# Pacing of the late embedding-row gathers on the Pool queue with extra semaphore waits

A Trainium2 kernel in raw Bass, reviewed for correctness before it was run.

## The reference

~~~python
import numpy as np
import jax
import jax.numpy as jnp
def _softmax(x, axis=-1):
    return jax.nn.softmax(x, axis=axis)
def _gelu(x):
    return jax.nn.gelu(x, approximate=True)
def _silu(x):
    return jax.nn.silu(x)
def _sigmoid(x):
    return jax.nn.sigmoid(x)
def _layernorm(x, axis=-1, eps=1e-05):
    m = jnp.mean(x, axis=axis, keepdims=True)
    v = jnp.var(x, axis=axis, keepdims=True)
    return (x - m) / jnp.sqrt(v + eps)
def _scatter_add(tgt, idx, src, axis=0):
    return tgt.at[idx].add(src)
def _segment_sum(src, seg, n):
    return jax.ops.segment_sum(src, seg, n)
kernel_name = 'mk_dlrm_tower_d1_rec_r8_5bc315'
def setup_inputs(seed: int=0):
    np.random.seed(seed)
    _w = jnp.asarray
    def _rec_inputs():
        import jax
        import jax.numpy as jnp
        _tk = jax.random.key(seed)
        ids = jnp.stack([jax.random.randint(jax.random.fold_in(_tk, 200 + f), (512,), 0, v, jnp.int32) for f, v in enumerate([12500, 1000, 1250, 12500, 125000, 1250, 12500, 12500, 1250, 1000, 1000, 1000, 1250, 1250, 1250, 1000, 1250, 12500, 1250, 1250, 1250, 1000, 1000, 1250, 1250, 1000])], axis=1)
        tbl_0 = 0.05 * jax.random.normal(jax.random.fold_in(_tk, 500 + 0), (12500, 128), jnp.float32)
        tbl_1 = 0.05 * jax.random.normal(jax.random.fold_in(_tk, 500 + 1), (1000, 128), jnp.float32)
        tbl_2 = 0.05 * jax.random.normal(jax.random.fold_in(_tk, 500 + 2), (1250, 128), jnp.float32)
        tbl_3 = 0.05 * jax.random.normal(jax.random.fold_in(_tk, 500 + 3), (12500, 128), jnp.float32)
        tbl_4 = 0.05 * jax.random.normal(jax.random.fold_in(_tk, 500 + 4), (125000, 128), jnp.float32)
        tbl_5 = 0.05 * jax.random.normal(jax.random.fold_in(_tk, 500 + 5), (1250, 128), jnp.float32)
        tbl_6 = 0.05 * jax.random.normal(jax.random.fold_in(_tk, 500 + 6), (12500, 128), jnp.float32)
        tbl_7 = 0.05 * jax.random.normal(jax.random.fold_in(_tk, 500 + 7), (12500, 128), jnp.float32)
        tbl_8 = 0.05 * jax.random.normal(jax.random.fold_in(_tk, 500 + 8), (1250, 128), jnp.float32)
        tbl_9 = 0.05 * jax.random.normal(jax.random.fold_in(_tk, 500 + 9), (1000, 128), jnp.float32)
        tbl_10 = 0.05 * jax.random.normal(jax.random.fold_in(_tk, 500 + 10), (1000, 128), jnp.float32)
        tbl_11 = 0.05 * jax.random.normal(jax.random.fold_in(_tk, 500 + 11), (1000, 128), jnp.float32)
        tbl_12 = 0.05 * jax.random.normal(jax.random.fold_in(_tk, 500 + 12), (1250, 128), jnp.float32)
        tbl_13 = 0.05 * jax.random.normal(jax.random.fold_in(_tk, 500 + 13), (1250, 128), jnp.float32)
        tbl_14 = 0.05 * jax.random.normal(jax.random.fold_in(_tk, 500 + 14), (1250, 128), jnp.float32)
        tbl_15 = 0.05 * jax.random.normal(jax.random.fold_in(_tk, 500 + 15), (1000, 128), jnp.float32)
        tbl_16 = 0.05 * jax.random.normal(jax.random.fold_in(_tk, 500 + 16), (1250, 128), jnp.float32)
        tbl_17 = 0.05 * jax.random.normal(jax.random.fold_in(_tk, 500 + 17), (12500, 128), jnp.float32)
        tbl_18 = 0.05 * jax.random.normal(jax.random.fold_in(_tk, 500 + 18), (1250, 128), jnp.float32)
        tbl_19 = 0.05 * jax.random.normal(jax.random.fold_in(_tk, 500 + 19), (1250, 128), jnp.float32)
        tbl_20 = 0.05 * jax.random.normal(jax.random.fold_in(_tk, 500 + 20), (1250, 128), jnp.float32)
        tbl_21 = 0.05 * jax.random.normal(jax.random.fold_in(_tk, 500 + 21), (1000, 128), jnp.float32)
        tbl_22 = 0.05 * jax.random.normal(jax.random.fold_in(_tk, 500 + 22), (1000, 128), jnp.float32)
        tbl_23 = 0.05 * jax.random.normal(jax.random.fold_in(_tk, 500 + 23), (1250, 128), jnp.float32)
        tbl_24 = 0.05 * jax.random.normal(jax.random.fold_in(_tk, 500 + 24), (1250, 128), jnp.float32)
        tbl_25 = 0.05 * jax.random.normal(jax.random.fold_in(_tk, 500 + 25), (1000, 128), jnp.float32)
        _rk = jax.random.fold_in(_tk, 7)
        r_dense_features = -0.000520686 + 1.00062 * jax.random.normal(jax.random.fold_in(_rk, 101), (512, 128), jnp.float32)
        W_top1 = 0.0405887 * jax.random.normal(jax.random.fold_in(_tk, 801), (607, 512), jnp.float32)
        W_top2 = 0.0441942 * jax.random.normal(jax.random.fold_in(_tk, 802), (512, 256), jnp.float32)
        W_top3 = 0.0625 * jax.random.normal(jax.random.fold_in(_tk, 803), (256, 1), jnp.float32)
        b_top1 = jnp.zeros((512,), jnp.float32)
        b_top2 = jnp.zeros((256,), jnp.float32)
        return (r_dense_features, ids, tbl_0, tbl_1, tbl_2, tbl_3, tbl_4, tbl_5, tbl_6, tbl_7, tbl_8, tbl_9, tbl_10, tbl_11, tbl_12, tbl_13, tbl_14, tbl_15, tbl_16, tbl_17, tbl_18, tbl_19, tbl_20, tbl_21, tbl_22, tbl_23, tbl_24, tbl_25, W_top1, b_top1, W_top2, b_top2, W_top3)
    r_dense_features, ids, tbl_0, tbl_1, tbl_2, tbl_3, tbl_4, tbl_5, tbl_6, tbl_7, tbl_8, tbl_9, tbl_10, tbl_11, tbl_12, tbl_13, tbl_14, tbl_15, tbl_16, tbl_17, tbl_18, tbl_19, tbl_20, tbl_21, tbl_22, tbl_23, tbl_24, tbl_25, W_top1, b_top1, W_top2, b_top2, W_top3 = _rec_inputs()
    def _L0_rec_setup():
        import jax, jax.numpy as jnp
        import numpy as np
        NUM_SPARSE = 26
        EMBED_DIM = 128
        BATCH = 2048
        key = jax.random.key(seed)
        k1, k2 = jax.random.split(key)
        dense_features = jax.random.normal(k1, (BATCH, EMBED_DIM), dtype=jnp.float32)
        sparse_features = jax.random.normal(k2, (BATCH, NUM_SPARSE, EMBED_DIM), dtype=jnp.float32)
        return {'dense_features': dense_features, 'sparse_features': sparse_features}
    _L0_rec_all = _L0_rec_setup()
    _L0_rec_in = {k: v for k, v in _L0_rec_all.items() if k in ()}
    del _L0_rec_all
    return {'r_dense_features': r_dense_features, 'ids': ids, 'tbl_0': tbl_0, 'tbl_1': tbl_1, 'tbl_2': tbl_2, 'tbl_3': tbl_3, 'tbl_4': tbl_4, 'tbl_5': tbl_5, 'tbl_6': tbl_6, 'tbl_7': tbl_7, 'tbl_8': tbl_8, 'tbl_9': tbl_9, 'tbl_10': tbl_10, 'tbl_11': tbl_11, 'tbl_12': tbl_12, 'tbl_13': tbl_13, 'tbl_14': tbl_14, 'tbl_15': tbl_15, 'tbl_16': tbl_16, 'tbl_17': tbl_17, 'tbl_18': tbl_18, 'tbl_19': tbl_19, 'tbl_20': tbl_20, 'tbl_21': tbl_21, 'tbl_22': tbl_22, 'tbl_23': tbl_23, 'tbl_24': tbl_24, 'tbl_25': tbl_25, 'W_top1': W_top1, 'b_top1': b_top1, 'W_top2': W_top2, 'b_top2': b_top2, 'W_top3': W_top3}
def reference(r_dense_features, ids, tbl_0, tbl_1, tbl_2, tbl_3, tbl_4, tbl_5, tbl_6, tbl_7, tbl_8, tbl_9, tbl_10, tbl_11, tbl_12, tbl_13, tbl_14, tbl_15, tbl_16, tbl_17, tbl_18, tbl_19, tbl_20, tbl_21, tbl_22, tbl_23, tbl_24, tbl_25, W_top1, b_top1, W_top2, b_top2, W_top3):
    import jax
    import jax.numpy as jnp
    def _L0_rec_ref(dense_features, sparse_features):
        import jax, jax.numpy as jnp
        import numpy as np
        NUM_SPARSE = 26
        EMBED_DIM = 128
        BATCH = 2048
        F = NUM_SPARSE + 1
        combined = jnp.concatenate([dense_features[:, None, :], sparse_features], axis=1)
        interactions = jnp.einsum('bfd,bgd->bfg', combined, combined)
        iu, ju = jnp.triu_indices(F, k=1)
        interactions_flat = interactions[:, iu, ju]
        return jnp.concatenate([dense_features, interactions_flat], axis=1)
    e = jnp.stack([tbl_0[ids[:, 0]], tbl_1[ids[:, 1]], tbl_2[ids[:, 2]], tbl_3[ids[:, 3]], tbl_4[ids[:, 4]], tbl_5[ids[:, 5]], tbl_6[ids[:, 6]], tbl_7[ids[:, 7]], tbl_8[ids[:, 8]], tbl_9[ids[:, 9]], tbl_10[ids[:, 10]], tbl_11[ids[:, 11]], tbl_12[ids[:, 12]], tbl_13[ids[:, 13]], tbl_14[ids[:, 14]], tbl_15[ids[:, 15]], tbl_16[ids[:, 16]], tbl_17[ids[:, 17]], tbl_18[ids[:, 18]], tbl_19[ids[:, 19]], tbl_20[ids[:, 20]], tbl_21[ids[:, 21]], tbl_22[ids[:, 22]], tbl_23[ids[:, 23]], tbl_24[ids[:, 24]], tbl_25[ids[:, 25]]], axis=1)
    z = _L0_rec_ref(r_dense_features, e)
    z = z.reshape(z.shape[0], -1)
    h = jnp.concatenate([z, r_dense_features], axis=1)
    h = jnp.maximum(h @ W_top1 + b_top1, 0.0)
    h = jnp.maximum(h @ W_top2 + b_top2, 0.0)
    y = h @ W_top3
    return y
_drawn_inputs = setup_inputs
def setup_inputs(seed=0):
    import zlib
    import numpy as np
    out = dict(_drawn_inputs(seed))
    spreads = {'b_top1': (0.0, 0.1), 'b_top2': (0.0, 0.1)}
    factors = {}
    for name, (base, spread) in spreads.items():
        noise = np.random.default_rng([zlib.crc32(name.encode()), seed]).standard_normal(out[name].shape)
        drawn = base * np.exp(spread * noise) if base else spread * noise
        out[name] = jnp.asarray(drawn.astype(out[name].dtype))
    for name, factor in factors.items():
        out[name] = (out[name] * factor).astype(out[name].dtype)
    return out
~~~

## The kernel before

This version passed the check below.

~~~python
import concourse.bass as bass
from concourse import mybir
from contextlib import ExitStack
F32 = mybir.dt.float32
F32R = mybir.dt.float32r
I32 = mybir.dt.int32
ACT = mybir.ActivationFunctionType
ALU = mybir.AluOpType
P = 128
B = 512
TILES = B // P
ROWS = [12500, 1000, 1250, 12500, 125000, 1250, 12500, 12500, 1250, 1000, 1000, 1000, 1250,
        1250, 1250, 1000, 1250, 12500, 1250, 1250, 1250, 1000, 1000, 1250, 1250, 1000]
NTAB = len(ROWS)
NF = NTAB + 1
SLOTS = 32
ONE_HOT = [1, 9, 10, 11, 15, 21, 22, 2, 5, 8, 12]
GATHERED = [f for f in range(NTAB) if f not in ONE_HOT]
KP = 125
CHUNKS = [ROWS[f] // KP for f in ONE_HOT]
MAXC = max(CHUNKS)
CHUNK0 = [sum(CHUNKS[:i]) for i in range(len(ONE_HOT) + 1)]
NOH, NG = len(ONE_HOT), len(GATHERED)
SLOT_FEATURE = [0] + [f + 1 for f in GATHERED] + [f + 1 for f in ONE_HOT]
GROUP = 4
GROUPS = [list(range(a, min(a + GROUP, NG))) for a in range(0, NG, GROUP)]
NGR = len(GROUPS)
NG_COL = NF - 1
QUADS = P // 32
Q = P // QUADS
CHUNK_Q = 8
NCH = Q // CHUNK_Q
BLOCKS = [(0, 4), (4, 4), (8, 4), (12, 4), (16, 4), (20, 2), (22, 2), (24, 1), (25, 1)]
BLOCK_OFF = [sum(n * (NF - 1 - g) for g, n in BLOCKS[:i]) for i in range(len(BLOCKS) + 1)]
NPAIR = BLOCK_OFF[-1] + 1
KT = NPAIR // P
assert KT * P == NPAIR
BANKS2 = [[0], [1], [2], [3], [4], [5, 6], [7, 8]]
NB2 = len(BANKS2)
HALVES, HB, HQ = 2, B // 2, 2 * Q
H1, H2 = 512, 256
N1, N2 = H1 // P, H2 // P
K1 = KT + 1
OH_RING, IDS_RING, IDS_BANKS = 10, 3, 4
IDS_AHEAD = 2
W1_LO = [(0, 3), (1, 0)]
WARM_UP, STAY_WARM = 6, 5
SPLIT_P = 112
def pair_rows_of_w1():
    rows = []
    for g0, n in BLOCKS:
        for g in range(g0, g0 + n):
            for f in range(g0 + 1, NF):
                if f <= g:
                    rows.append(None)
                    continue
                i, j = sorted((SLOT_FEATURE[g], SLOT_FEATURE[f]))
                rows.append(P + i * NF - i * (i + 1) // 2 + (j - i - 1))
    return rows
ACT_CHUNK = [(i, c) for i in range(NOH) for c in ((7,) if CHUNKS[i] == 8 else (5, 9))]
DVE_CHUNK = [(i, c) for i in range(NOH) for c in range(CHUNKS[i]) if (i, c) not in ACT_CHUNK]
def chunks_made(chunks, i):
    return len([k for k in chunks if k[0] <= i])
PIECES = [[(0, 4), (4, CHUNKS[0])]] + [[(0, c)] for c in CHUNKS[1:]]
def pieces_split(i, c=None):
    return sum(len(p) for p in PIECES[:i]) + len([p for p in PIECES[i] if c is None or p[0] <= c])
ALL_GROUPS = [(t, g) for t in range(TILES) for g in range(NGR)]
FIRST_TABLE = 2
EARLY = ALL_GROUPS[:NOH - FIRST_TABLE - 1]
def early_groups(i):
    return EARLY[i - FIRST_TABLE:i - FIRST_TABLE + 1] if i >= FIRST_TABLE else []
REST = {t: [(t, g) for g in range(NGR) if (t, g) not in EARLY] for t in range(TILES)}
BESIDE_GRAM = {0: REST[1][:NCH], 1: [REST[2][0], None, REST[2][1]],
               2: [REST[3][0], None, REST[3][1]], 3: []}
AFTER_PAIRS, AFTER_TURN, AFTER_LAYER1 = REST[2][2:3], REST[2][3:4], REST[2][4:]
AFTER_LAYER2, AFTER_LAYER3, LAST_GROUPS = REST[3][2:3], REST[3][3:4], REST[3][4:]
BEFORE_GRAM = {0: REST[0], 1: REST[1][NCH:], 2: AFTER_LAYER1, 3: LAST_GROUPS}
def gram_groups(t):
    return [("group", *k) for k in BEFORE_GRAM[t] + BESIDE_GRAM[t] if k]
def turn_fills(h):
    return [("turn", h, k) for k in range(KT)]
LOOK_ORDER = [("dense",)] + [("group", *k) for k in EARLY] + gram_groups(0) + gram_groups(1)
LOOK_ORDER += [("group", *k) for k in AFTER_PAIRS] + turn_fills(0) + [("group", *k) for k in AFTER_TURN]
LOOK_ORDER += gram_groups(2) + [("layer2", 0, n) for n in range(N2)]
LOOK_ORDER += [("group", *k) for k in AFTER_LAYER2 + AFTER_LAYER3]
LOOK_ORDER += gram_groups(3) + turn_fills(1) + [("layer2", 1, n) for n in range(N2)]
LOOK = {what: n for n, what in enumerate(LOOK_ORDER)}
assert all(("group", *k) in LOOK for k in ALL_GROUPS)
def look_on_act(what):
    return what[0] == "layer2" or (what[0] == "group" and what[2] % 2 == 1)
LOOK_ACT = [w for w in LOOK_ORDER if look_on_act(w)]
LOOK_DVE = [w for w in LOOK_ORDER if not look_on_act(w)]
LATE_ORDER = [("table", i) for i in range(NOH)]
for _h in range(HALVES):
    LATE_ORDER += [("layer1", _h, 0), ("layer1", _h, 1)]
LATE_ORDER += [("layer3", HALVES - 1)]
LATE = {what: n for n, what in enumerate(LATE_ORDER)}
def late_on_act(what):
    return what[0] == "table"
LATE_ACT = [w for w in LATE_ORDER if late_on_act(w)]
LATE_DVE = [w for w in LATE_ORDER if not late_on_act(w)]
PAIR_BANKS = 4
Y0_BANK = PAIR_BANKS - 1
PAIR_NEED = [max(k for k in range(NB2) if BLOCK_OFF[BANKS2[k][0]] < (kt + 1) * P) for kt in range(KT)]
ROWS_OUT = 3 * 32 + NF
def build(nc, dense, ids_rows, ids_hot, tables, w1, w2, b2, w3, out):
    with ExitStack() as ctx:
        def sb(name, shape, dt=F32):
            return ctx.enter_context(nc.sbuf_tensor(name, shape, dt))
        def sem(name):
            return ctx.enter_context(nc.semaphore(name))
        idx = sb("idx", [P, TILES, NTAB], I32)
        ids = sb("ids", [P, IDS_RING, B])
        warm = sb("warm", [P, 1])
        row0 = {c: sb(f"row_of_partition_{c}", [P, c]) for c in sorted(set(CHUNKS))}
        x_rows = sb("x_rows", [P, TILES, P])
        e_rows = sb("e_rows", [P, 2, NG, P])
        table = sb("table", [P, 2, MAXC, P])
        table_hi = sb("table_hi", [P, 2, MAXC, P], F32R)
        table_lo = sb("table_lo", [P, 2, MAXC, P], F32R)
        onehot = sb("onehot", [P, OH_RING, B], F32R)
        distance = sb("distance", [P, 2, B])
        eT = sb("eT", [P, B, SLOTS])
        x_hi = sb("x_hi", [P, B], F32R)
        x_lo = sb("x_lo", [P, B], F32R)
        dots = sb("dots", [P, NG_COL, HQ])
        pair_rows = sb("pair_rows", [HQ, QUADS, NPAIR])
        pT_hi = sb("pT_hi", [P, KT, HB], F32R)
        pT_lo = sb("pT_lo", [P, KT, HB], F32R)
        w1_raw = sb("w1_raw", [P, K1 + 1, H1])
        w1_hi = sb("w1_hi", [P, K1, H1], F32R)
        w1_lo = sb("w1_lo", [P, K1, H1], F32R)
        ids_in_sb = dots[0:NOH, 0:B // HQ, :].rearrange("i a b -> i (a b)").bitcast(I32)
        pick = w1_hi[0:NOH, 0:3, :].rearrange("k a b -> k (a b)")[:, 0:NOH * P].rearrange("k (i p) -> k i p", p=P)
        ids_rounded = w1_hi[0:NOH, 3, :]
        w2_raw = sb("w2_raw", [P, N1, H2])
        w2_hi = sb("w2_hi", [P, N1, H2], F32R)
        w2_lo = sb("w2_lo", [P, N1, H2], F32R)
        w3_sb = sb("w3_sb", [P, N2])
        b2_sb = sb("b2_sb", [P, N2])
        h1_hi = onehot[:, 0:2, :].rearrange("p a (k b) -> p (a k) b", b=HB)
        h1_lo = onehot[:, 2:4, :].rearrange("p a (k b) -> p (a k) b", b=HB)
        h2 = sb("h2", [P, N2, HB])
        y = table[0:1, 1, 0:B // P, :].rearrange("p c d -> p (c d)")
        ident = sb("ident", [P, P])
        one_col = sb("one_col", [P, P])
        look = ctx.enter_context(nc.psum_tensor("look", [P, 2, B], F32))
        gram = ctx.enter_context(nc.psum_tensor("gram", [P, 2, CHUNK_Q, P], F32))
        late = ctx.enter_context(nc.psum_tensor("late", [P, 2, B], F32))
        idx_in = sem("idx_in")
        ids_in = sem("ids_in")
        pick_ready = sem("pick_ready")
        ids_rounded_ready = sem("ids_rounded_ready")
        ids_full = sem("ids_full")
        ids0_ready = sem("ids0_ready")
        ids_ready = sem("ids_ready")
        table0_in = [sem(f"table0_in{k}") for k in range(2)]
        table_in = [sem(f"table_in{k}") for k in range(2)]
        x_in = sem("x_in")
        w_in = sem("w_in")
        rows_in = [[sem(f"rows_in{t}_{g}") for g in range(NGR)] for t in range(TILES)]
        y_out = sem("y_out")
        ident_ready = sem("ident_ready")
        row0_ready = sem("row0_ready")
        pads_ready = sem("pads_ready")
        bias_one = sem("bias_one")
        hi_ready = sem("hi_ready")
        lo_ready = sem("lo_ready")
        distance_ready = sem("distance_ready")
        pair_full = sem("pair_full")
        pair_act = sem("pair_act")
        pair_dve = sem("pair_dve")
        onehot_act = sem("onehot_act")
        onehot_dve = sem("onehot_dve")
        onehot_used = sem("onehot_used")
        look_full = sem("look_full")
        look_act = sem("look_act")
        look_dve = sem("look_dve")
        x_hi_ready = sem("x_hi_ready")
        w_sum = sem("w_sum")
        w_hi = sem("w_hi")
        w_lo = sem("w_lo")
        gram_full = sem("gram_full")
        dots_act = sem("dots_act")
        dots_dve = sem("dots_dve")
        y0_full = sem("y0_full")
        late_full = sem("late_full")
        late_act = sem("late_act")
        late_dve = sem("late_dve")
        pT_hi_ready = sem("pT_hi_ready")
        h1_hi_ready = sem("h1_hi_ready")
        block = ctx.enter_context(nc.Block())
        def wait_look_done(eng, what):
            if look_on_act(what):
                eng.wait_ge(look_act, LOOK_ACT.index(what) + 1)
            else:
                eng.wait_ge(look_dve, LOOK_DVE.index(what) + 1)
        def wait_look_full(eng, what):
            eng.wait_ge(look_full, LOOK[what] + 1)
        def wait_late_done(eng, what):
            if late_on_act(what):
                eng.wait_ge(late_act, LATE_ACT.index(what) + 1)
            else:
                eng.wait_ge(late_dve, LATE_DVE.index(what) + 1)
        def wait_pairs_done(eng, h, k):
            fills = h * NB2 + k + 1
            odd = h * (NB2 // 2) + (k + 1) // 2
            eng.wait_ge(pair_act, fills - odd)
            if odd:
                eng.wait_ge(pair_dve, odd)
        def wait_late_full(eng, what):
            eng.wait_ge(late_full, LATE[what] + 1)
        def wait_onehot_free(eng, free):
            if free < 0:
                return
            k = max(a for a in range(NOH) if CHUNK0[a] <= free)
            if free == CHUNK0[k + 1] - 1:
                wait_late_full(eng, ("table", k))
            else:
                eng.wait_ge(onehot_used, free + 1 - k)
        @block.sync
        def _(sp):
            def load_table(i):
                c = CHUNKS[i]
                if i >= 2:
                    sp.wait_ge(lo_ready, pieces_split(i - 2))
                rows = tables[ONE_HOT[i]].rearrange("(p c) d -> p c d", c=c)
                for lo, hi in ((0, SPLIT_P), (SPLIT_P, KP)):
                    sp.dma_start(table[lo:hi, i % 2, 0:c, :], rows[lo:hi, :, :]).then_inc(table_in[i % 2], 16)
            sp.dma_start(ids_in_sb[:, :], ids_hot).then_inc(ids_in, 16)
            for k, (a, c) in enumerate(PIECES[0]):
                rows = tables[ONE_HOT[0]].rearrange("(p c) d -> p c d", c=CHUNKS[0])
                for lo, hi in ((0, SPLIT_P), (SPLIT_P, KP)):
                    sp.dma_start(table[lo:hi, 0, a:c, :], rows[lo:hi, a:c, :]).then_inc(table0_in[k], 16)
            load_table(1)
            sp.dma_start(x_rows[:, :, :], dense.rearrange("(t p) d -> p t d", p=P)).then_inc(x_in, 16)
            for i in range(2, NOH):
                load_table(i)
                if i == NOH - 1:
                    wait_late_full(sp, ("table", NOH - 2))
                    sp.dma_start(w1_raw[:, :, :], w1).then_inc(w_in, 16)
                    sp.dma_start(w2_raw[:, :, :], w2).then_inc(w_in, 16)
                    sp.dma_start(b2_sb[:, :], b2).then_inc(w_in, 16)
                    sp.dma_start(w3_sb[:, :], w3).then_inc(w_in, 16)
            wait_late_done(sp, ("layer3", HALVES - 1))
            sp.dma_start(out, y[:, :]).then_inc(y_out, 16)
            sp.wait_ge(y_out, 16)
        @block.gpsimd
        def _(pool):
            for c in sorted(row0):
                pool.iota(row0[c][:, :], pattern=[[1, c]], base=0, channel_multiplier=c,
                          allow_small_or_imprecise_dtypes=True).then_inc(row0_ready, 1)
            pool.memset(one_col[:, :], 1.0).then_inc(ident_ready, 1)
            pool.wait_ge(ident_ready, 1)
            pool.affine_select(out=ident[:, :], in_=one_col[:, :], compare_op=ALU.is_equal, fill=0.0,
                               base=0, pattern=[[-1, P]], channel_multiplier=1).then_inc(ident_ready, 1)
            pool.memset(pair_rows[:, :, NPAIR - 1:NPAIR], 1.0).then_inc(bias_one, 1)
            pool.wait_ge(idx_in, 16)
            for t, g in ALL_GROUPS:
                if t >= 2:
                    wait_look_full(pool, ("group", t - 2, g))
                for s in GROUPS[g]:
                    f = GATHERED[s]
                    pool.indirect_dma_start(
                        out=e_rows[:, t % 2, s, :], out_offset=None, in_=tables[f][:, :],
                        in_offset=bass.IndirectOffsetOnAxis(ap=idx[:, t, f:f + 1], axis=0)
                    ).then_inc(rows_in[t][g], 16)
        def pair_bank(k):
            bank = k % PAIR_BANKS
            return gram[:, bank // 2, bank % 2 * 4:bank % 2 * 4 + 4, :]
        def ids_bank(i):
            return gram[:, i % IDS_BANKS // 2, i % 2 * 4:i % 2 * 4 + 4, :].rearrange("p q c -> p (q c)")
        def wait_ids(eng, i):
            if i == 0:
                eng.wait_ge(ids0_ready, 1)
            else:
                eng.wait_ge(ids_ready, i)
        y0_bank = pair_bank(Y0_BANK).rearrange("p q c -> p (q c)")
        eT_flat = eT[:, :, :].rearrange("d b s -> d (b s)")
        @block.tensor
        def _(pe):
            def look_bank(what):
                n = LOOK[what]
                if n >= 2:
                    wait_look_done(pe, LOOK_ORDER[n - 2])
                return look[:, n % 2, :]
            def late_bank(what):
                n = LATE[what]
                if n >= 2:
                    wait_late_done(pe, LATE_ORDER[n - 2])
                return late[:, n % 2, :]
            def turn_dense():
                pe.wait_ge(ident_ready, 2)
                pe.wait_ge(x_in, 16)
                bank = look_bank(("dense",))
                for t in range(TILES):
                    last = pe.transpose(bank[:, t * P:(t + 1) * P], x_rows[:, t, :], ident[:, :])
                last.then_inc(look_full, 1)
            def one_hot_product(i):
                bank = late_bank(("table", i))
                for c in range(CHUNKS[i]):
                    if c in [a for a, _ in PIECES[i]]:
                        pe.wait_ge(hi_ready, pieces_split(i, c))
                        pe.wait_ge(lo_ready, pieces_split(i, c))
                    if (i, c) in ACT_CHUNK:
                        pe.wait_ge(onehot_act, ACT_CHUNK.index((i, c)) + 1)
                    else:
                        pe.wait_ge(onehot_dve, DVE_CHUNK.index((i, c)) + 1)
                    hot = onehot[0:KP, (CHUNK0[i] + c) % OH_RING, :]
                    pe.matmul(bank, table_hi[0:KP, i % 2, c, :], hot, start=c == 0, stop=False)
                    last = pe.matmul(bank, table_lo[0:KP, i % 2, c, :], hot, start=False, stop=c == CHUNKS[i] - 1)
                    if c < CHUNKS[i] - 1:
                        last.then_inc(onehot_used, 1)
                last.then_inc(late_full, 1)
            def turn_group(t, g):
                bank = look_bank(("group", t, g))
                pe.wait_ge(rows_in[t][g], 16 * len(GROUPS[g]))
                for k, s in enumerate(GROUPS[g]):
                    last = pe.transpose(bank[:, k * P:(k + 1) * P], e_rows[:, t % 2, s, :], ident[:, :])
                last.then_inc(look_full, 1)
            def gram_tile(t):
                upto = LOOK["group", t, NGR - 1]
                if t == 0:
                    wait_late_done(pe, ("table", NOH - 1))
                    pe.wait_ge(pads_ready, 1)
                pe.wait_ge(look_act, len([w for w in LOOK_ACT if LOOK[w] <= upto]))
                pe.wait_ge(look_dve, len([w for w in LOOK_DVE if LOOK[w] <= upto]))
                if t == 2:
                    wait_pairs_done(pe, 0, NB2 - 1)
                for c in range(NCH):
                    n = t * NCH + c
                    if n >= 2:
                        pe.wait_ge(dots_act, n - 1)
                        pe.wait_ge(dots_dve, n - 1)
                    for q in range(CHUNK_Q):
                        b = t * P + (c * CHUNK_Q + q) * QUADS
                        last = pe.matmul(gram[0:ROWS_OUT, n % 2, q, 0:QUADS * NG_COL],
                                         eT_flat[:, b * SLOTS:b * SLOTS + ROWS_OUT],
                                         eT[:, b:b + QUADS, 0:NG_COL], start=True, stop=True)
                    last.then_inc(gram_full, 1)
                    if c < len(BESIDE_GRAM[t]) and BESIDE_GRAM[t][c]:
                        turn_group(*BESIDE_GRAM[t][c])
            def pairs_half(h):
                pe.wait_ge(dots_act, 2 * (h + 1) * NCH)
                pe.wait_ge(dots_dve, 2 * (h + 1) * NCH)
                for k, blocks in enumerate(BANKS2):
                    if k >= PAIR_BANKS:
                        wait_pairs_done(pe, h, k - PAIR_BANKS)
                    bank = pair_bank(k)
                    g0, g1 = BLOCKS[blocks[0]][0], sum(BLOCKS[blocks[-1]])
                    for g in range(g0, g1):
                        last = pe.transpose(bank[0:HQ, g - g0, 0:ROWS_OUT], dots[0:ROWS_OUT, g, :],
                                            ident[0:ROWS_OUT, 0:ROWS_OUT])
                    last.then_inc(pair_full, 1)
            def turn_pairs(h, k):
                bank = look_bank(("turn", h, k))
                pe.wait_ge(bias_one, 1)
                wait_pairs_done(pe, h, PAIR_NEED[k])
                for j in range(QUADS):
                    last = pe.transpose(bank[:, j * HQ:(j + 1) * HQ], pair_rows[:, j, k * P:(k + 1) * P],
                                        ident[0:HQ, 0:HQ])
                last.then_inc(look_full, 1)
            def layer1_tile(bank, n, k, hi, lo, first, last_one):
                o = bank[:, (n % 2) * HB:(n % 2 + 1) * HB]
                rows = slice(n * P, (n + 1) * P)
                pe.matmul(o, w1_hi[:, k, rows], hi, start=first, stop=False, skip_group_check=True)
                pe.matmul(o, w1_hi[:, k, rows], lo, start=False, stop=False, skip_group_check=True)
                return pe.matmul(o, w1_lo[:, k, rows], hi, start=False, stop=last_one, skip_group_check=True)
            def layer1_dense(h, i):
                if h == 0:
                    pe.wait_ge(w_hi, 1)
                    pe.wait_ge(w_lo, len(W1_LO))
                cols = slice(h * HB, (h + 1) * HB)
                bank = late_bank(("layer1", h, i))
                for n in (2 * i, 2 * i + 1):
                    layer1_tile(bank, n, KT, x_hi[:, cols], x_lo[:, cols], n % 2 == 0, False)
            def layer1_pairs(h):
                def step(i, k):
                    bank = late[:, LATE["layer1", h, i] % 2, :]
                    wait_look_done(pe, ("turn", h, k))
                    for n in (2 * i, 2 * i + 1):
                        last = layer1_tile(bank, n, k, pT_hi[:, k, :], pT_lo[:, k, :], False, k == KT - 1)
                    return last
                step(0, 0)
                step(1, 0)
                for i in range(2):
                    for k in range(1, KT):
                        last = step(i, k)
                    last.then_inc(late_full, 1)
            def layer2(h):
                if h == 0:
                    pe.wait_ge(w_hi, 2)
                    pe.wait_ge(w_lo, len(W1_LO) + 1)
                banks = [look_bank(("layer2", h, n)) for n in range(N2)]
                def step(n, k):
                    o = banks[n][:, 0:HB]
                    rows = slice(n * P, (n + 1) * P)
                    pe.matmul(o, w2_hi[:, k, rows], h1_hi[:, k, :], start=k == 0, stop=False)
                    pe.matmul(o, w2_hi[:, k, rows], h1_lo[:, k, :], start=False, stop=False)
                    return pe.matmul(o, w2_lo[:, k, rows], h1_hi[:, k, :], start=False, stop=k == N1 - 1)
                wait_late_done(pe, ("layer1", h, 0))
                for n in range(N2):
                    for k in (0, 1):
                        step(n, k)
                wait_late_done(pe, ("layer1", h, 1))
                for n in range(N2):
                    for k in (2, 3):
                        last = step(n, k)
                    last.then_inc(look_full, 1)
            def layer3(h):
                if h == 0:
                    wait_pairs_done(pe, 1, Y0_BANK)
                bank = y0_bank if h == 0 else late_bank(("layer3", h))
                for k in range(N2):
                    wait_look_done(pe, ("layer2", h, k))
                    last = pe.matmul(bank[0:1, 0:HB], w3_sb[:, k:k + 1], h2[:, k, :], start=k == 0, stop=k == N2 - 1)
                last.then_inc(y0_full if h == 0 else late_full, 1)
            def groups(ks):
                for k in ks:
                    turn_group(*k)
            def spread_ids(i):
                if i >= NOH:
                    return
                if i >= IDS_BANKS:
                    wait_ids(pe, i - IDS_BANKS)
                pe.matmul(ids_bank(i), pick[:, i, :], ids_rounded[:, :], start=True, stop=True).then_inc(ids_full, 1)
            pe.wait_ge(ident_ready, 2)
            for _ in range(WARM_UP):
                pe.matmul(gram[:, 0, 0, :], ident[:, :], ident[:, :], start=True, stop=True)
            pe.wait_ge(pick_ready, 1)
            pe.wait_ge(ids_rounded_ready, 1)
            for i in range(IDS_AHEAD + 1):
                spread_ids(i)
            for _ in range(STAY_WARM):
                pe.matmul(gram[:, 1, 4, :], ident[:, :], ident[:, :], start=True, stop=True)
            for i in range(NOH):
                one_hot_product(i)
                spread_ids(i + IDS_AHEAD + 1)
                if i == 0:
                    turn_dense()
                groups(early_groups(i))
            groups(BEFORE_GRAM[0])
            gram_tile(0)
            groups(BEFORE_GRAM[1])
            gram_tile(1)
            layer1_dense(0, 0)
            layer1_dense(0, 1)
            pairs_half(0)
            groups(AFTER_PAIRS)
            for k in range(KT):
                turn_pairs(0, k)
            groups(AFTER_TURN)
            layer1_pairs(0)
            groups(BEFORE_GRAM[2])
            gram_tile(2)
            layer2(0)
            groups(AFTER_LAYER2 + AFTER_LAYER3 + BEFORE_GRAM[3])
            layer1_dense(1, 0)
            gram_tile(3)
            layer1_dense(1, 1)
            pairs_half(1)
            for k in range(KT - 1):
                turn_pairs(1, k)
            layer3(0)
            turn_pairs(1, KT - 1)
            layer1_pairs(1)
            layer2(1)
            layer3(1)
        def group_copy(eng, copy, t, g, done):
            what = ("group", t, g)
            n = len(GROUPS[g])
            wait_look_full(eng, what)
            s = 1 + GROUPS[g][0]
            copy(eT[:, t * P:(t + 1) * P, s:s + n],
                 look[:, LOOK[what] % 2, 0:n * P].rearrange("d (f b) -> d b f", f=n)).then_inc(done, 1)
        def dots_copy(copy, t, c, j):
            n = t * NCH + c
            rows = slice(32 * j, min(32 * j + 32, ROWS_OUT))
            q0 = (t % 2) * Q + c * CHUNK_Q
            return copy(dots[rows, :, q0:q0 + CHUNK_Q],
                        gram[rows, n % 2, :, j * NG_COL:(j + 1) * NG_COL].rearrange("f q g -> f g q"))
        def pair_copy(copy, k):
            first = BLOCKS[BANKS2[k][0]][0]
            for blk in BANKS2[k]:
                g0, ng = BLOCKS[blk]
                src = pair_bank(k)[0:HQ, g0 - first:g0 - first + ng, :].rearrange(
                    "q g (j f) -> q g j f", j=QUADS)[:, :, :, g0 + 1:NF]
                dst = pair_rows[:, :, BLOCK_OFF[blk]:BLOCK_OFF[blk + 1]].rearrange(
                    "q j (g w) -> q g j w", g=ng)
                last = copy(dst, src)
            return last
        def turned(h, k):
            src = look[:, LOOK["turn", h, k] % 2, 0:HB].rearrange("p (j q) -> p j q", j=QUADS)
            return [src] + [t[:, k, :].rearrange("p (q j) -> p j q", j=QUADS) for t in (pT_hi, pT_lo)]
        @block.scalar
        def _(act):
            def copy(dst, src):
                return act.activation(dst, src, ACT.Copy)
            def split_hi(i):
                if i >= 2:
                    wait_late_full(act, ("table", i - 2))
                for k, (a, c) in enumerate(PIECES[i]):
                    if i == 0:
                        act.wait_ge(table0_in[k], 16 * 2)
                    else:
                        act.wait_ge(table_in[i % 2], 16 * 2 * (i // 2 + i % 2))
                    copy(table_hi[0:KP, i % 2, a:c, :], table[0:KP, i % 2, a:c, :]).then_inc(hi_ready, 1)
            def one_hot(i, c):
                n = ACT_CHUNK.index((i, c))
                free = CHUNK0[i] + c - OH_RING
                act.activation(distance[0:KP, n % 2, :], ids[0:KP, i % IDS_RING, :], ACT.Abs,
                               bias=row0[CHUNKS[i]][0:KP, c:c + 1], scale=-1.0).then_inc(distance_ready, 1)
                wait_onehot_free(act, free)
                act.wait_ge(distance_ready, n + 1)
                act.activation(onehot[0:KP, (free + OH_RING) % OH_RING, :], distance[0:KP, n % 2, :], ACT.Relu,
                               bias=1.0, scale=-1.0).then_inc(onehot_act, 1)
            def table_copy(i):
                wait_late_full(act, ("table", i))
                copy(eT[:, :, 1 + NG + i], late[:, LATE["table", i] % 2, :]).then_inc(late_act, 1)
            act.dma_start(idx[:, :, :], ids_rows).then_inc(idx_in, 16)
            act.wait_ge(row0_ready, len(row0))
            copy(warm[:, :], row0[CHUNKS[0]][:, 0:1])
            split_hi(0)
            def copy_ids(i):
                if i >= NOH:
                    return
                act.wait_ge(ids_full, i + 1)
                if i >= IDS_RING:
                    act.wait_ge(onehot_dve, chunks_made(DVE_CHUNK, i - IDS_RING))
                    act.wait_ge(onehot_act, chunks_made(ACT_CHUNK, i - IDS_RING))
                copy(ids[:, i % IDS_RING, :], ids_bank(i)).then_inc(ids_ready, 1)
            def groups(ks):
                for k in ks:
                    if look_on_act(("group", *k)):
                        group_copy(act, copy, *k, look_act)
            def one_hots(i):
                wait_ids(act, i)
                for c in [c for a, c in ACT_CHUNK if a == i]:
                    one_hot(i, c)
            copy_ids(1)
            for i in range(NOH):
                if i + 1 < NOH:
                    split_hi(i + 1)
                one_hots(i)
                copy_ids(i + 2)
                if i == 1:
                    wait_look_full(act, ("dense",))
                    bank = look[:, LOOK["dense",] % 2, :]
                    copy(eT[:, :, 0], bank)
                    copy(x_hi[:, :], bank).then_inc(x_hi_ready, 1)
                if i >= 1:
                    table_copy(i - 1)
                groups(early_groups(i - 1))
            table_copy(NOH - 1)
            groups(early_groups(NOH - 1))
            def dots_tile(t):
                if t == 2:
                    act.wait_ge(pair_full, NB2)
                for c in range(NCH):
                    act.wait_ge(gram_full, t * NCH + c + 1)
                    dots_copy(copy, t, c, 0)
                    dots_copy(copy, t, c, 1).then_inc(dots_act, 1)
                    groups([k for k in BESIDE_GRAM[t][c:c + 1] if k])
                    if (t, c) == (0, 1):
                        act.wait_ge(w_sum, 1)
                        copy(w1_hi[:, :, :], w1_raw[:, 0:K1, :]).then_inc(w_hi, 1)
                    if (t, c) == (1, 1):
                        copy(w2_hi[:, :, :], w2_raw[:, :, :]).then_inc(w_hi, 1)
            def pairs_half(h):
                if h:
                    wait_look_full(act, ("turn", h - 1, KT - 1))
                for k in range(0, NB2, 2):
                    act.wait_ge(pair_full, h * NB2 + k + 1)
                    pair_copy(copy, k).then_inc(pair_act, 1)
            def turn_hi(h):
                if h:
                    wait_late_full(act, ("layer1", h - 1, 1))
                for k in range(KT):
                    wait_look_full(act, ("turn", h, k))
                    src, hi, _ = turned(h, k)
                    copy(hi, src).then_inc(pT_hi_ready, 1)
            def h1_split(h):
                if h:
                    wait_look_full(act, ("layer2", h - 1, N2 - 1))
                for i in range(2):
                    wait_late_full(act, ("layer1", h, i))
                    act.activation(h1_hi[:, 2 * i:2 * i + 2, :], late[:, LATE["layer1", h, i] % 2, :].rearrange(
                        "n (k b) -> n k b", k=2), ACT.Relu).then_inc(h1_hi_ready, 1)
            def h2_relu(h):
                if h:
                    act.wait_ge(y0_full, 1)
                for n in range(N2):
                    wait_look_full(act, ("layer2", h, n))
                    act.activation(h2[:, n, :], look[:, LOOK["layer2", h, n] % 2, 0:HB],
                                   ACT.Relu, bias=b2_sb[:, n:n + 1]).then_inc(look_act, 1)
            groups(BEFORE_GRAM[0])
            dots_tile(0)
            groups(BEFORE_GRAM[1])
            dots_tile(1)
            pairs_half(0)
            groups(AFTER_PAIRS)
            turn_hi(0)
            groups(AFTER_TURN)
            h1_split(0)
            groups(BEFORE_GRAM[2])
            dots_tile(2)
            h2_relu(0)
            groups(AFTER_LAYER2 + AFTER_LAYER3 + BEFORE_GRAM[3])
            dots_tile(3)
            pairs_half(1)
            turn_hi(1)
            h1_split(1)
            h2_relu(1)
        @block.vector
        def _(dve):
            copy = dve.tensor_copy
            def split_lo(i, piece=0):
                for a, c in PIECES[i][piece:piece + 1]:
                    dve.wait_ge(hi_ready, pieces_split(i, a))
                    dve.tensor_tensor(table_lo[0:KP, i % 2, a:c, :], table[0:KP, i % 2, a:c, :],
                                      table_hi[0:KP, i % 2, a:c, :].bitcast(F32), ALU.subtract
                                      ).then_inc(lo_ready, 1)
            def one_hot(i, c):
                n = CHUNK0[i] + c
                wait_onehot_free(dve, n - OH_RING)
                dve.tensor_scalar(onehot[0:KP, n % OH_RING, :], ids[0:KP, i % IDS_RING, :],
                                  row0[CHUNKS[i]][0:KP, c:c + 1], None, ALU.is_equal).then_inc(onehot_dve, 1)
            dve.wait_ge(ident_ready, 2)
            copy(pick[:, :, :], ident[0:NOH, 0:NOH].rearrange("k (i o) -> k i o", o=1).to_broadcast([NOH, NOH, P])).then_inc(pick_ready, 1)
            dve.wait_ge(ids_in, 16)
            copy(ids_rounded[:, :], ids_in_sb[:, :]).then_inc(ids_rounded_ready, 1)
            dve.wait_ge(row0_ready, len(row0))
            dve.wait_ge(ids_full, 1)
            copy(ids[:, 0, :], ids_bank(0)).then_inc(ids0_ready, 1)
            def groups(ks):
                for k in ks:
                    if not look_on_act(("group", *k)):
                        group_copy(dve, copy, *k, look_dve)
            def one_hots(i, mine):
                for c in mine:
                    one_hot(i, c)
            mine = [c for a, c in DVE_CHUNK if a == 0]
            dve.wait_ge(ids0_ready, 1)
            one_hots(0, mine[:1])
            split_lo(0, 0)
            one_hots(0, mine[1:3])
            split_lo(0, 1)
            one_hots(0, mine[3:])
            for i in range(NOH):
                if i + 1 < NOH:
                    mine = [c for a, c in DVE_CHUNK if a == i + 1]
                    wait_ids(dve, i + 1)
                    one_hots(i + 1, mine[:3])
                    split_lo(i + 1)
                    one_hots(i + 1, mine[3:])
                if i == 1:
                    dve.wait_ge(x_hi_ready, 1)
                    dve.tensor_tensor(x_lo[:, :], look[:, LOOK["dense",] % 2, :], x_hi[:, :].bitcast(F32),
                                      ALU.subtract).then_inc(look_dve, 1)
                groups(early_groups(i - 1))
                if i == NOH - 2:
                    dve.memset(eT[:, :, NF:SLOTS], 0.0).then_inc(pads_ready, 1)
            groups(early_groups(NOH - 1))
            def dots_tile(t):
                if t == 2:
                    dve.wait_ge(pair_full, NB2)
                for c in range(NCH):
                    dve.wait_ge(gram_full, t * NCH + c + 1)
                    dots_copy(copy, t, c, 2)
                    dots_copy(copy, t, c, 3).then_inc(dots_dve, 1)
                    groups([k for k in BESIDE_GRAM[t][c:c + 1] if k])
                    if (t, c) == (0, 0):
                        dve.wait_ge(w_in, 16 * 4)
                        dve.tensor_tensor(w1_raw[:, KT, :], w1_raw[:, KT, :], w1_raw[:, KT + 1, :], ALU.add
                                          ).then_inc(w_sum, 1)
                    if (t, c) in W1_LO:
                        dve.wait_ge(w_hi, 1)
                        k = slice(W1_LO.index((t, c)) * K1 // 2, (W1_LO.index((t, c)) + 1) * K1 // 2)
                        dve.tensor_tensor(w1_lo[:, k, :], w1_raw[:, k, :], w1_hi[:, k, :].bitcast(F32), ALU.subtract
                                          ).then_inc(w_lo, 1)
            def pairs_half(h):
                if h:
                    wait_look_full(dve, ("turn", h - 1, KT - 1))
                for k in range(1, NB2, 2):
                    dve.wait_ge(pair_full, h * NB2 + k + 1)
                    pair_copy(copy, k).then_inc(pair_dve, 1)
            def turn_lo(h):
                for k in range(KT):
                    dve.wait_ge(pT_hi_ready, KT * h + k + 1)
                    src, hi, lo = turned(h, k)
                    dve.tensor_tensor(lo, src, hi.bitcast(F32), ALU.subtract).then_inc(look_dve, 1)
            def h1_rest(h):
                for i in range(2):
                    dve.wait_ge(h1_hi_ready, 2 * h + i + 1)
                    rows = slice(2 * i, 2 * i + 2)
                    dve.scalar_tensor_tensor(out=h1_lo[:, rows, :],
                                             in0=late[:, LATE["layer1", h, i] % 2, :].rearrange(
                                                 "n (k b) -> n k b", k=2),
                                             scalar=0.0, in1=h1_hi[:, rows, :].bitcast(F32),
                                             op0=ALU.max, op1=ALU.subtract).then_inc(late_dve, 1)
            def y_copy(h):
                if h == 0:
                    dve.wait_ge(y0_full, 1)
                    copy(y[0:1, 0:HB], y0_bank[0:1, 0:HB])
                else:
                    wait_late_full(dve, ("layer3", h))
                    copy(y[0:1, h * HB:(h + 1) * HB], late[0:1, LATE["layer3", h] % 2, 0:HB]).then_inc(late_dve, 1)
            groups(BEFORE_GRAM[0])
            dots_tile(0)
            groups(BEFORE_GRAM[1])
            dots_tile(1)
            dve.wait_ge(w_hi, 2)
            dve.tensor_tensor(w2_lo[:, :, :], w2_raw[:, :, :], w2_hi[:, :, :].bitcast(F32), ALU.subtract
                              ).then_inc(w_lo, 1)
            pairs_half(0)
            groups(AFTER_PAIRS)
            turn_lo(0)
            groups(AFTER_TURN)
            h1_rest(0)
            groups(BEFORE_GRAM[2])
            dots_tile(2)
            groups(AFTER_LAYER2 + AFTER_LAYER3 + BEFORE_GRAM[3])
            dots_tile(3)
            pairs_half(1)
            turn_lo(1)
            y_copy(0)
            h1_rest(1)
            y_copy(1)
def kernel(**inputs):
    import numpy as np
    import concourse.bacc as bacc
    from concourse.bass_utils import run_bass_kernel_spmd
    ids = np.ascontiguousarray(inputs["ids"])
    w1 = np.ascontiguousarray(inputs["W_top1"])
    npairs = NF * (NF - 1) // 2
    w1_rows = np.zeros((NPAIR + 2 * P, H1), w1.dtype)
    w1_rows[NPAIR - 1] = inputs["b_top1"]
    for n, r in enumerate(pair_rows_of_w1()):
        if r is not None:
            w1_rows[n] = w1[r]
    w1_rows[NPAIR:NPAIR + P] = w1[0:P]
    w1_rows[NPAIR + P:] = w1[P + npairs:]
    arrays = {
        "dense": np.ascontiguousarray(inputs["r_dense_features"]),
        "ids_rows": np.ascontiguousarray(ids.reshape(TILES, P, NTAB).transpose(1, 0, 2)),
        "ids_hot": np.ascontiguousarray(ids.T[ONE_HOT]),
        "w1": np.ascontiguousarray(w1_rows.reshape(K1 + 1, P, H1).transpose(1, 0, 2)),
        "w2": np.ascontiguousarray(np.asarray(inputs["W_top2"]).reshape(N1, P, H2).transpose(1, 0, 2)),
        "b2": np.ascontiguousarray(np.asarray(inputs["b_top2"]).reshape(N2, P).T),
        "w3": np.ascontiguousarray(np.asarray(inputs["W_top3"]).reshape(N2, P).T),
    }
    for f in range(NTAB):
        arrays[f"tbl_{f}"] = np.ascontiguousarray(inputs[f"tbl_{f}"])
    nc = bacc.Bacc("TRN2", target_bir_lowering=False, num_devices=1)
    ap = {name: nc.dram_tensor(f"in_{name}", a.shape, mybir.dt.from_np(a.dtype), kind="ExternalInput").ap()
          for name, a in arrays.items()}
    out = nc.dram_tensor("out_y", (1, B), F32, kind="ExternalOutput").ap()
    build(nc, ap["dense"], ap["ids_rows"], ap["ids_hot"], [ap[f"tbl_{f}"] for f in range(NTAB)],
          ap["w1"], ap["w2"], ap["b2"], ap["w3"], out)
    r = run_bass_kernel_spmd(nc, [{f"in_{name}": a for name, a in arrays.items()}], core_ids=[0])
    return r.results[0]["out_y"].reshape(B, 1)
~~~

## The change

The Pool engine issues 16 groups of indirect row gathers as fast as the two `e_rows` halves come free. From group 10 on, the change makes it pause before each group until the previous group has landed except for one gather's worth of completions. This keeps only a few gathers in flight late in the kernel, so the last table loads and the weight loads see less competing DMA traffic, while one gather stays outstanding so the queue does not run empty. The data path and its other synchronisation stay as they were.

~~~diff
--- before.py
+++ after.py
@@ -42,8 +42,9 @@
 N1, N2 = H1 // P, H2 // P
 K1 = KT + 1
 OH_RING, IDS_RING, IDS_BANKS = 10, 3, 4
 IDS_AHEAD = 2
+PAUSED_FROM = 10
 W1_LO = [(0, 3), (1, 0)]
 WARM_UP, STAY_WARM = 6, 5
 SPLIT_P = 112
 def pair_rows_of_w1():
@@ -258,8 +259,12 @@
             pool.wait_ge(idx_in, 16)
             for t, g in ALL_GROUPS:
                 if t >= 2:
                     wait_look_full(pool, ("group", t - 2, g))
+                k = ALL_GROUPS.index((t, g))
+                if k >= PAUSED_FROM:
+                    t1, g1 = ALL_GROUPS[k - 1]
+                    pool.wait_ge(rows_in[t1][g1], 16 * len(GROUPS[g1]) - 16)
                 for s in GROUPS[g]:
                     f = GATHERED[s]
                     pool.indirect_dma_start(
                         out=e_rows[:, t % 2, s, :], out_offset=None, in_=tables[f][:, :],
~~~

## The check

The check is the build for the chip, then a run in the instruction-level simulator with its race detector on. The run must end, and the outputs must be finite and agree with the reference within bounds. The ways it can end:

A. it passes
B. a data race: two accesses to the same memory (SBUF, PSUM or DRAM) that nothing orders, a PSUM bank conflict among them
C. a semaphore race: a wait that different increments can meet, or an increment or clear that is not ordered with a wait and can change what the wait sees
D. deadlock or hang: instructions wait on each other for ever, whether the build finds the cycle, the simulator stops, or the run times out
E. NaN or inf turns up in an output or on the way
F. wrong values: finite, but they differ from the reference by more than the check allows
G. a read of memory that was never written or still holds another tile's data, or an access out of bounds
H. the build refuses the kernel: no space, an operand or instruction that the hardware rules do not allow, or a check of the builder such as low-precision accumulation
I. the chip stops the program with an error

## The review, before the run

Only the Pool loop changes. The risk lies in the new wait and in anything that depends on when Pool issues its gathers.

**Shape of the loop.** `NOH` is 11, so `NG` is 15 and `GROUPS` has lengths 4, 4, 4, 3. `ALL_GROUPS` has 16 entries, and `PAUSED_FROM = 10` is (2,2). Six new waits result:
- (2,2) and (2,3) wait for 48 on `rows_in[2][1]` and `rows_in[2][2]`.
- (3,0) waits for 32 on `rows_in[2][3]`, a group of three.
- (3,1), (3,2) and (3,3) wait for 48 on `rows_in[3][0..2]`.

**Deadlock.** Each wait names gathers that Pool issued in the previous trip. Those DMAs need nothing more from Pool or PE, and the totals of 64 or 48 exceed the thresholds of 48 or 32. Every wait can be met. Safe.

**`e_rows` reuse.** The half `t % 2` is still protected by `wait_look_full(pool, ("group", t - 2, g))`. PE still waits for the whole group with `pe.wait_ge(rows_in[t][g], 16 * len(GROUPS[g]))`. The change removes no ordering edge. Safe.

**Indices, shapes and names.** `t1, g1 = ALL_GROUPS[k - 1]` is in range, and `k` shadows nothing used later in the Pool body. No buffer, PSUM bank, dtype or arithmetic changes. The `idx_in` wait still precedes all gathers. No new semaphore is allocated.

**The semaphore count itself.** This place deserves the least trust: `pool.wait_ge(rows_in[t1][g1], 16 * len(GROUPS[g1]) - 16)`. The four gathers of (2,1) go out back to back, each with `.then_inc(rows_in[t][g], 16)`, and no wait separates them. All four can be in flight on one semaphore when Pool reaches the wait for 48.

The value 48 can come from gathers 1, 2, 3, or from 1, 2, 4, or from any other three. It can also come from partial engine completions spread over all four. The Trainium skill's page on DMA says a completion count is the sum of up to 16 independent engine increments. It warns that two in-flight DMAs sharing a semaphore can satisfy an intermediate threshold before the earlier one has landed. Sharing the Pool queue does not order their writes.

Could another wait already order them? Before (2,2), Pool waits for `("group", 0, 2)`. Before the t = 3 groups it waits for `("group", 1, g)`. `EARLY` is `ALL_GROUPS[:8]`, which is all of t = 0 and 1, so none of these waits says that any t = 2 or t = 3 gather has landed. All six waits stay ambiguous.

The rest of the kernel avoids this pattern. `w_in` is awaited only at `16 * 4`. The two halves of a table are awaited together as `16 * 2`. Table 0's two pieces have separate semaphores in `table0_in`, although SP issues both. Each (t, g) has its own `rows_in`. Intermediate values are awaited only on semaphores that one in-order engine increments, such as `look_full`, or across DMA rounds already separated by a wait, such as `table_in` behind `lo_ready`. The new line is the only wait below the sum of DMAs concurrently in flight.

No consumer reads data on the strength of this wait, because PE waits for the full count. The numbers should therefore be right even when the wait is met by an unexpected set of increments. A detector that checks semaphores would still object to the wait itself, first at (2,2). Waiting for the full `16 * len(GROUPS[g1])`, or giving the last gather of a group its own semaphore, would remove the ambiguity.

The main doubt is whether the detector treats DMAs from one Pool queue as completing in order. If it does, 48 always means the first three gathers, and the version passes.

A 25%, B 2%, C 69%, D 2%, E 0%, F 0%, G 1%, H 1%, I 0%.

Forecast: C.

## The result

The version failed with a semaphore race.

~~~text
SemaphoreRace: Pool (I-223) waits for semaphore $122 rows_in2_1 >= 48, which can be met by Pool (I-210) (incremented it to 16), Pool (I-213) (incremented it to 32), Pool (I-216) (incremented it to 48) and also by Pool (I-213) (incremented it to 32), Pool (I-216) (incremented it to 48), Pool (I-219) (incremented it to 64): on hardware the wait may pass after either.
~~~

## The repair

A later version passed the same check. Against the failing version:

~~~diff
--- before.py
+++ after.py
@@ -261,9 +261,9 @@
                 if t >= 2:
                     wait_look_full(pool, ("group", t - 2, g))
                 k = ALL_GROUPS.index((t, g))
-                if k >= PAUSED_FROM:
+                if k >= PAUSED_FROM and k % 2 == 0:
                     t1, g1 = ALL_GROUPS[k - 1]
-                    pool.wait_ge(rows_in[t1][g1], 16 * len(GROUPS[g1]) - 16)
+                    pool.wait_ge(rows_in[t1][g1], 16 * len(GROUPS[g1]))
                 for s in GROUPS[g]:
                     f = GATHERED[s]
                     pool.indirect_dma_start(
~~~

## Why

The fault is one wait:

`pool.wait_ge(rows_in[t1][g1], 16 * len(GROUPS[g1]) - 16)`

`NG` is 15, so `GROUPS` has lengths 4, 4, 4, 3 and `NGR` is 4. Index `k` of (t, g) in `ALL_GROUPS` is therefore `4 * t + g`. With `PAUSED_FROM = 10`, the first trip that takes the new branch is (2,2), and there `(t1, g1)` is (2,1).

In the trip before, Pool issues the four gathers of (2,1). Each carries `.then_inc(rows_in[t][g], 16)`, and no wait on `rows_in2_1` stands between them. They are the only increments of `rows_in2_1`, so the message's I-210, I-213, I-216 and I-219, counting up to 16, 32, 48 and 64, are these four.

Next, Pool waits for `("group", 0, 2)`. That wait concerns t = 0 and says nothing about the gathers of (2,1). Pool then waits for 64 − 16 = 48.

Three of four increments reach 48, and any three will do. The tool names two such sets: I-210, I-213, I-216, and I-213, I-216, I-219. The first leaves the last gather in flight; the second leaves the first one in flight. The tool does not take issue order on the Pool queue for completion order, so the wait has no single meaning and it reports a semaphore race.

The other five new waits have the same shape. Those at (2,3), (3,1), (3,2) and (3,3) ask for 48 of 64, and the one at (3,0) asks for 32 of 48. The message covers only (2,2). That the others would be refused as well follows from the same arithmetic but was not run.

**The repair.** The deciding line is `pool.wait_ge(rows_in[t1][g1], 16 * len(GROUPS[g1]))`. The threshold is now the sum of all increments on that semaphore, so only the complete set of gathers can meet it. This is a cure: the wait now means that the whole previous group has landed.

The condition `and k % 2 == 0` keeps the pause at k = 10, 12 and 14 and drops it at 11, 13 and 15. The remaining waits are 64 on `rows_in[2][1]`, 48 on `rows_in[2][3]` and 64 on `rows_in[3][1]`. Dropping a wait removes that wait's ambiguity, but the parity test alone could not have helped, because the reported wait is at k = 10, which is even. By the argument above the full count alone would be enough, with all six pauses kept; that was not run. The parity test changes how often Pool pauses, and with it how many gathers may be outstanding.

The evidence does not settle whether either form of pacing makes the kernel faster, since no timing is shown. It also does not show the failing version's output values, because the check stopped at the race.

## On a chip

Wrong results are not to be expected: PE reads `e_rows` only after the full count `16 * len(GROUPS[g])`, and Pool reuses a half only after `wait_look_full`, so an early or unexpected pass of the new wait only changes when Pool issues its next gathers. What is lost is the meaning of the pause, since the Trainium skill's page on DMA says that an intermediate semaphore value does not tell which bytes have landed and that DMAs on one queue are not ordered. This rests on the code and that page; no chip run is shown.

## The review in hindsight

The review was right, down to the line and the trip. The step that decided it was comparing the threshold with everything that could be in flight: "All four can be in flight on one semaphore when Pool reaches the wait for 48." It then looked for another wait that might order the four gathers, and ruled out `wait_look_full` because those waits reach only t = 0 and t = 1.

It also kept two questions apart: whether any data is read on the strength of the wait, and whether the wait itself is well defined. The first answer is harmless, and it did not let that excuse the second. Its stated doubt, that the detector might treat one Pool queue as completing in order, was the right open question, and the message answers it. The sets it listed as examples differ from the second set in the message, but it covered that with "any other three".

## What to carry to other kernels

When a change adds a wait on a semaphore that several DMAs increment, add up every increment that can reach that semaphore by then, those of DMAs that have already landed included. If the threshold is below that sum and no earlier wait or drain orders the DMAs, different sets can meet it, even when all were issued on one queue and even when the wait only paces the issue. Wait for the full sum, as the repair does. That the data stays safe through other waits does not clear the pacing wait.
